# A change to a kernel

A Trainium2 kernel in Tile for eight cores. Each change is traced through the code before it is run; then its result is given, and at the end why.

## The inputs

From the reference program:

~~~python
kernel_name = 'mk_perceiver_d1_seqx_r4_cfb34f'
~~~

The reference program's inputs, by name, type and shape, before any split over the cores:

~~~text
x: bfloat16 [8, 64, 256]
ctx_1024: bfloat16 [8, 1601, 256]
L0_xattn_W_kv: bfloat16 [256, 512]
L0_xattn_W_q: bfloat16 [256, 256]
L0_xattn_W_proj: bfloat16 [256, 256]
L0_xattn_b_proj: bfloat16 [256]
L0_attn_Wq: bfloat16 [256, 256]
L0_attn_bq: bfloat16 [256]
L0_attn_Wk: bfloat16 [256, 256]
L0_attn_bk: bfloat16 [256]
L0_attn_Wv: bfloat16 [256, 256]
L0_attn_bv: bfloat16 [256]
L0_attn_Wo: bfloat16 [256, 256]
L0_attn_bo: bfloat16 [256]
L0_attn_layerscale: bfloat16 [256]
L0_ffn_Wg: bfloat16 [256, 1]
L0_ffn_Wq: bfloat16 [256, 256]
L0_ffn_Wk: bfloat16 [256, 256]
L0_ffn_Wv: bfloat16 [256, 256]
L0_ffn_Wo: bfloat16 [256, 256]
~~~

## The kernel

This version passes the check below.

~~~python
from contextlib import ExitStack
from concourse import bass, mybir
F32 = mybir.dt.float32
BF16 = mybir.dt.bfloat16
ALU = mybir.AluOpType
ACTF = mybir.ActivationFunctionType
AX = mybir.AxisListType
D = 256
NQ = 64
NT = 13
LAST = 65
EPS = 1e-5
CHUNKS = [(256, 512), (512, 1024), (1024, 1600)]
def input_shard_spec():
    every = ("core_a", "core_b", "hbm")
    return {"x": (every, None, None), "ctx_1024": (every, None, None)}
def kernel(tc, ins, outs):
    nc = tc.nc
    out = outs[0]
    V, S, P, T = nc.vector, nc.scalar, nc.gpsimd, nc.tensor
    with ExitStack() as es:
        cp = es.enter_context(tc.sbuf_pool(name="const", bufs=1))
        wp = es.enter_context(tc.sbuf_pool(name="work", bufs=2))
        ps_o = es.enter_context(tc.psum_pool(name="ps_o", bufs=1))
        ms = es.enter_context(ExitStack())
        ms.enter_context(tc.manual_schedule(engines={V.engine, S.engine, T.engine, P.engine, nc.sync.engine}))
        def load(eng, name, shape, src, dtype=BF16):
            t = cp.tile(shape, dtype, name=name)
            eng.dma_start(out=t[:], in_=src)
            return t
        def wload(eng, key, cols=256):
            return load(eng, "w_" + key, [128, 2, cols], ins[key][:, :].rearrange("(k p) f -> p k f", p=128))
        def col(eng, key):
            src = ins[key]
            src = src[:, :].rearrange("f o -> (f o)") if len(src.shape) == 2 else src[:]
            return load(eng, "c_" + key, [128, 2], src.rearrange("(k p) -> p k", p=128))
        cen = cp.tile([128, 2, D], BF16, name="cen")
        ident = cp.tile([128, 128], BF16, name="ident")
        zt = cp.tile([128, 512], BF16, name="zt")
        hm = cp.tile([128, 2, 4], F32, name="hm")
        on256 = cp.tile([128, 128], BF16, name="on256")
        ones = cp.tile([128, 128], BF16, name="ones")
        vaug = cp.tile([128, NT, 8, 33], BF16, name="vaug")
        V.memset(zt[:], 0.0)
        V.memset(cen[:], -1.0 / 256)
        V.memset(ident[:], 0.0)
        sy = nc.sync
        ctxT = cp.tile([128, 2, NT * 128], BF16, name="ctxT")
        xT = cp.tile([128, 2, NQ], BF16, name="xT")
        wkv = cp.tile([128, 2, 512], BF16, name="wkv")
        kvsrc = ins["L0_xattn_W_kv"][:, :].rearrange("(k p) f -> p k f", p=128)
        ctx0 = ins["ctx_1024"]
        sy.dma_start_transpose(out=xT[:], in_=ins["x"][0, :, :])
        c0 = load(S, "c0", [128, 2, D], ctx0[0, 0:256, :].rearrange("(t p) f -> p t f", p=128))
        P.dma_start(out=wkv[:, :, 0:256], in_=kvsrc[:, :, 0:256])
        wq = wload(S, "L0_xattn_W_q")
        S.preload_act_table_set("natural_log_exp_and_others")
        S.dma_start(out=wkv[:, :, 256:512], in_=kvsrc[:, :, 256:512])
        for i, (lo, hi) in enumerate(CHUNKS):
            sy.dma_start_transpose(out=ctxT[:, :, lo:hi], in_=ctx0[0, lo:hi, :])
        sy.dma_start(out=ctxT[:, :, 1600], in_=ctx0[0, 1600, :].rearrange("(k p) -> p k", p=128))
        craw = cp.tile([128, 6, D], BF16, name="craw")
        sy.dma_start_transpose(out=craw[:, 0:2, :], in_=ins["L0_attn_Wq"][:, :])
        sy.dma_start_transpose(out=craw[:, 2:4, :], in_=ins["L0_attn_Wk"][:, :])
        woT = cp.tile([128, 2, D], BF16, name="woT")
        sy.dma_start_transpose(out=woT[:], in_=ins["L0_attn_Wo"][:, :])
        lsrow = ins["L0_attn_layerscale"][:].rearrange("(o f) -> o f", o=1)
        lsb = load(sy, "lsb", [128, D], lsrow.broadcast_to([128, D]))
        bvc = col(sy, "L0_attn_bv")
        sy.dma_start(out=craw[:, 4:6, :], in_=ins["L0_xattn_W_proj"][:, :].rearrange("(k p) f -> p k f", p=128))
        wproj = craw[:, 4:6, :]
        x_sb = cp.tile([128, D], BF16, name="x_sb")
        V.memset(x_sb[NQ:128, :], 0.0)
        rows = cp.tile([128, D], BF16, name="rows")
        V.memset(rows[:], 0.0)
        for i, key in enumerate(("L0_xattn_b_proj", "L0_attn_bq", "L0_attn_bk", "L0_attn_bo")):
            sy.dma_start(out=rows[i : i + 1, :], in_=ins[key][:].rearrange("(o f) -> o f", o=1))
        rscale = cp.tile([4, D], BF16, name="rscale")
        V.memset(rscale[:], 1.0)
        sy.dma_start(out=rscale[3:4, :], in_=lsrow)
        wgc = col(sy, "L0_ffn_Wg")
        sy.dma_start(out=x_sb[0:NQ, :], in_=ins["x"][0, :, :])
        bvB = cp.tile([128, 2, 128], BF16, name="bvB")
        awv = wload(sy, "L0_attn_Wv")
        fwq = wload(sy, "L0_ffn_Wq")
        fwk = wload(sy, "L0_ffn_Wk")
        fwv = wload(sy, "L0_ffn_Wv")
        fwo = wload(sy, "L0_ffn_Wo")
        V.memset(hm[:], 0.25)
        V.memset(on256[:], 1.0 / 256)
        V.memset(ones[:], 1.0)
        V.memset(vaug[:, :, :, 32:33], 1.0)
        P.affine_select(out=cen[:], in_=cen[:], pattern=[[128, 2], [-1, D]], compare_op=ALU.not_equal, fill=255.0 / 256, base=0, channel_multiplier=1)
        P.affine_select(out=ident[:], in_=ident[:], pattern=[[-1, 128]], compare_op=ALU.not_equal, fill=1.0, base=0, channel_multiplier=1)
        P.affine_select(out=hm[:], in_=hm[:], pattern=[[-64, 2], [-16, 4]], compare_op=ALU.is_ge, fill=0.0, base=0, channel_multiplier=1)
        P.affine_select(out=hm[:], in_=hm[:], pattern=[[64, 2], [16, 4]], compare_op=ALU.is_ge, fill=0.0, base=15, channel_multiplier=-1)
        hm4 = cp.tile([128, 4], F32, name="hm4")
        P.tensor_tensor(out=hm4[:], in0=hm[:, 0, :], in1=hm[:, 1, :], op=ALU.add)
        hmq = cp.tile([128, 4, NQ], BF16, name="hmq")
        V.tensor_copy(out=hmq[:], in_=hm4[:].unsqueeze(2).broadcast_to([128, 4, NQ]))
        hm2 = cp.tile([128, 2], F32, name="hm2")
        P.tensor_tensor(out=hm2[:], in0=hm4[:, 0:2], in1=hm4[:, 2:4], op=ALU.add)
        hm2q = cp.tile([128, 2, NQ], BF16, name="hm2q")
        P.tensor_copy(out=hm2q[:], in_=hm2[:].unsqueeze(2).broadcast_to([128, 2, NQ]))
        main = ExitStack()
        ps_w = main.enter_context(tc.psum_pool(name="ps_w", bufs=3))
        ps_s = main.enter_context(tc.psum_pool(name="ps_s", bufs=2))
        warm = ps_s.tile([128, 1024], F32, name="warm", tag="sp")
        def spin(n):
            for i in range(n):
                T.matmul(warm[:, (i % 2) * 512 : (i % 2) * 512 + 512], lhsT=zt[:, 0:128], rhs=zt[:], start=True, stop=True)
        spin(5)
        kt = cp.tile([128, 2, NT * 128], BF16, name="kt")
        po = ps_o.tile([128, 8, 33], F32, name="po", tag="po")
        qbd = cp.tile([128, 2, 4, NQ], BF16, name="qbd")
        def rows_of(t):
            return LAST if t == 12 else 128
        def kproj(t, eng=None, two=True, between=None):
            n = 256 if two else rows_of(t)
            kp = ps_w.tile([128, 2, 256], F32, name="kp", tag="w")
            for h in range(2):
                for k in range(2):
                    T.matmul(kp[:, h, :n], lhsT=wkv[:, k, h * 128 : (h + 1) * 128], rhs=ctxT[:, k, t * 128 : t * 128 + n], start=k == 0, stop=k == 1)
                if between is not None and h == 0:
                    between()
            (eng or V.tensor_copy)(out=kt[:, :, t * 128 : t * 128 + n], in_=kp[:, :, :n])
        def vproj(tt):
            vp = ps_w.tile([128, 2, 256], F32, name="vp", tag="w")
            for i, t in enumerate(tt):
                n = rows_of(t)
                for k in range(2):
                    T.matmul(vp[:n, i, :], lhsT=ctxT[:, k, t * 128 : t * 128 + n], rhs=wkv[:, k, 256:512], start=k == 0, stop=k == 1)
            for i, t in enumerate(tt):
                n = rows_of(t)
                V.tensor_copy(
                    out=vaug[:n, t, :, 0:32].rearrange("p h (j d) -> p h j d", j=2),
                    in_=vp[:n, i, :].rearrange("p (j h d) -> p h j d", j=2, h=8),
                )
        def scores(t):
            n = rows_of(t)
            sp = ps_s.tile([128, 1024], F32, name="sp", tag="sp")
            for h in range(2):
                for r in range(2):
                    sl = slice(64 * r, 64 * r + 64)
                    T.matmul(
                        sp[:n, r * 512 : (r + 1) * 512].rearrange("p (i h q) -> p h i q", i=4, h=2)[:, h],
                        lhsT=kt[sl, h, t * 128 : t * 128 + n],
                        rhs=qbd[sl, h, :, :],
                        start=True,
                        stop=True,
                        tile_position=(64 * r, 0),
                        skip_group_check=True,
                    )
            pt = wp.tile([128, 8, 2, NQ], BF16, name="pt", bufs=10)
            S.activation(out=pt[:n].rearrange("p a h q -> p (a h q)"), in_=sp[:n, :], func=ACTF.Exp)
            return pt
        def av(t, pt):
            n = rows_of(t)
            for p in range(8):
                T.matmul(po[:, p, :], lhsT=pt[:n, p, :, :].rearrange("p a b -> p (a b)"), rhs=vaug[:n, t, p, :], start=False, stop=t == NT - 1 and p == 7, skip_group_check=True)
        xcp = ps_w.tile([128, 2, NQ], F32, name="xcp", tag="w")
        for e in range(2):
            for k in range(2):
                T.matmul(xcp[:, e, :], lhsT=cen[:, k, e * 128 : (e + 1) * 128], rhs=xT[:, k, :], start=k == 0, stop=k == 1)
        c0p = ps_s.tile([128, 2, 8, 128], BF16, name="c0p", tag="sp")
        for t in range(2):
            for k in range(2):
                T.transpose(out=c0p[:, t, k, :], in_=c0[:, t, k * 128 : (k + 1) * 128], identity=ident[:])
        xsq = wp.tile([128, 2, NQ], BF16, name="xsq")
        S.activation(out=xsq[:], in_=xcp[:], func=ACTF.Square)
        xcb0 = wp.tile([128, 2, NQ], BF16, name="xcb0")
        V.tensor_copy(out=xcb0[:], in_=xcp[:])
        S.copy(out=ctxT[:, :, 0:128], in_=c0p[:, 0, 0:2, :])
        V.tensor_copy(out=ctxT[:, :, 128:256], in_=c0p[:, 1, 0:2, :])
        var0 = ps_w.tile([128, NQ], F32, name="var0", tag="w")
        for k in range(2):
            T.matmul(var0[:], lhsT=on256[:], rhs=xsq[:, k, :], start=k == 0, stop=k == 1)
        T.matmul(po[:].rearrange("p a b -> p (a b)"), lhsT=zt[:, 0:128], rhs=zt[:, 0:264], start=True, stop=False, skip_group_check=True)
        ln0 = wp.tile([128, NQ], F32, name="ln0")
        S.activation(out=ln0[:], in_=var0[:], func=ACTF.Ln, bias=EPS)
        rb0 = wp.tile([128, NQ], F32, name="rb0")
        S.activation(out=rb0[:], in_=ln0[:], func=ACTF.Exp, scale=-0.5)
        qps = ps_w.tile([128, 2, NQ], F32, name="qps", tag="w")
        def queries():
            for h in range(2):
                for k in range(2):
                    T.matmul(qps[:, h, :], lhsT=wq[:, k, h * 128 : (h + 1) * 128], rhs=xcb0[:, k, :], start=k == 0, stop=k == 1)
        queries()
        kproj(0, S.copy, False)
        kproj(1, S.copy, False)
        qn0 = wp.tile([128, 2, NQ], BF16, name="qn0")
        V.tensor_tensor(out=qn0[:], in0=qps[:], in1=rb0[:].unsqueeze(1).broadcast_to([128, 2, NQ]), op=ALU.mult)
        for h in range(2):
            V.tensor_tensor(out=qbd[:, h], in0=qn0[:, h].unsqueeze(1).broadcast_to([128, 4, NQ]), in1=hmq[:], op=ALU.mult)
        wov = cp.tile([128, 2, D], BF16, name="wov")
        bvo = cp.tile([128, D], BF16, name="bvo")
        vo = cp.tile([128, D], BF16, name="vo")
        voc = cp.tile([128, D], BF16, name="voc")
        aTT = cp.tile([128, 128], BF16, name="aTT")
        aT = cp.tile([128, 2, 128], BF16, name="aT")
        onT = cp.tile([128, 3, NQ], BF16, name="onT")
        ks = cp.tile([128, 3, NQ], BF16, name="ks")
        kn = cp.tile([128, 3, NQ], BF16, name="kn")
        for t_ in (bvo, vo, voc, aTT, aT, onT, ks, kn):
            P.memset(t_[:], 0.0)
        ident2 = cp.tile([128, NQ], F32, name="ident2")
        P.tensor_tensor(out=ident2[:], in0=ident[:, 0:NQ], in1=ident[:, NQ:128], op=ALU.add)
        tri = cp.tile([128, NQ], F32, name="tri")
        P.memset(tri[:], 1e-30)
        for g in range(2):
            sl = slice(64 * g, 64 * g + 64)
            P.affine_select(out=tri[sl], in_=tri[sl], pattern=[[-1, NQ]], compare_op=ALU.is_gt, fill=0.0, base=0, channel_multiplier=1)
        def fused(ps_u):
            pp = ps_u.tile([128, 2, D], F32, name="wov_ps", tag="u4")
            for d in range(2):
                for k in range(2):
                    T.matmul(pp[:, d, :], lhsT=awv[:, k, d * 128 : (d + 1) * 128], rhs=wols[:, k, :], start=k == 0, stop=k == 1)
            return pp
        def fused_bias():
            pb = ps_o.tile([128, D], F32, name="bvo_ps", tag="po")
            for k in range(2):
                T.matmul(pb[:], lhsT=bvB[:, k, :], rhs=wols[:, k, :], start=k == 0, stop=k == 1)
            return pb
        rowc = cp.tile([128, D], BF16, name="rowc")
        P.memset(rowc[:], 0.0)
        rowqk = cp.tile([128, 2, D], BF16, name="rowqk")
        P.memset(rowqk[:], 0.0)
        std = cp.tile([128, 128], BF16, name="std")
        P.memset(std[:], 0.0)
        sqa = cp.tile([128, 3, NQ], BF16, name="sqa")
        P.memset(sqa[:], 0.0)
        sqe = cp.tile([128, 3, NQ], BF16, name="sqe")
        sel = cp.tile([128, 4, 128], BF16, name="sel")
        P.tensor_copy(out=sel[:], in_=ident[:, 0:4].unsqueeze(2).broadcast_to([128, 4, 128]))
        cw = cp.tile([128, 6, D], BF16, name="cw")
        csum = cp.tile([128, 6], F32, name="csum")
        def centre(i):
            sl = slice(2 * i, 2 * i + 2)
            if i == 0:
                half = cp.tile([128, 2, 128], F32, name="half")
                P.tensor_tensor(out=half[:], in0=craw[:, sl, 0:128], in1=craw[:, sl, 128:256], op=ALU.add)
                w = 64
                while w:
                    P.tensor_tensor(out=half[:, :, 0:w], in0=half[:, :, 0:w], in1=half[:, :, w : 2 * w], op=ALU.add)
                    w //= 2
                P.tensor_scalar(out=csum[:, sl], in0=half[:, :, 0], scalar1=-1.0 / 256, scalar2=0.0, op0=ALU.mult, op1=ALU.add)
                P.tensor_tensor(out=cw[:, sl, :], in0=craw[:, sl, :], in1=csum[:, sl].unsqueeze(2).broadcast_to([128, 2, D]), op=ALU.add)
                return
            V.reduce_sum(out=csum[:, sl], in_=craw[:, sl, :], axis=AX.X)
            V.tensor_scalar(out=csum[:, sl], in0=csum[:, sl], scalar1=-1.0 / 256, scalar2=None, op0=ALU.mult)
            P.tensor_tensor(out=cw[:, sl, :], in0=craw[:, sl, :], in1=csum[:, sl].unsqueeze(2).broadcast_to([128, 2, D]), op=ALU.add)
        def centre_rows():
            rsum = cp.tile([4, 1], F32, name="rsum")
            V.reduce_sum(out=rsum[:], in_=rows[0:4, :], axis=AX.X)
            V.tensor_scalar(out=rsum[:], in0=rsum[:], scalar1=-1.0 / 256, scalar2=None, op0=ALU.mult)
            P.tensor_tensor(out=rowc[0:4, :], in0=rows[0:4, :], in1=rsum[:].broadcast_to([4, D]), op=ALU.add)
        wqT, wkT, wprc = cw[:, 0:2, :], cw[:, 2:4, :], cw[:, 4:6, :]
        centre(0)
        wols = cp.tile([128, 2, D], BF16, name="wols")
        P.tensor_tensor(out=wols[:], in0=woT[:], in1=lsb[:].unsqueeze(1).broadcast_to([128, 2, D]), op=ALU.mult)
        wgB = cp.tile([128, 2, 128], BF16, name="wgB")
        P.tensor_copy(out=bvB[:], in_=bvc[:].unsqueeze(2).broadcast_to([128, 2, 128]))
        P.tensor_copy(out=wgB[:], in_=wgc[:].unsqueeze(2).broadcast_to([128, 2, 128]))
        pts = {}
        def sc_(*tt):
            for t in tt:
                pts[t] = scores(t)
        def av_(t):
            av(t, pts.pop(t))
        kproj(2, None, False)
        sc_(0, 1)
        kproj(3, None, False)
        vproj([0, 1])
        sc_(2)
        kproj(4)
        vproj([2, 3])
        av_(0)
        sc_(3, 4)
        kproj(6)
        vproj([4, 5])
        av_(1)
        sc_(5, 6)
        kproj(8)
        vproj([6, 7])
        av_(2)
        P.tensor_tensor(out=rows[0:4, :], in0=rows[0:4, :], in1=rscale[:], op=ALU.mult)
        sc_(7, 8)
        kproj(10)
        centre(1)
        kproj(12, None, False)
        vproj([8, 9])
        centre_rows()
        sc_(9, 10)
        vproj([10, 11])
        vproj([12])
        centre(2)
        av_(3)
        for i in range(2):
            P.tensor_scalar(out=rowqk[0:4, i, :], in0=rowc[0:4, :], scalar1=ident[0:4, 1 + i : 2 + i], scalar2=0.0, op0=ALU.mult, op1=ALU.add)
        every = cp.tile([NQ, 8, D], BF16, name="every")
        parts = [slice(0, 24), slice(24, 64)]
        gather = ExitStack()
        cc = gather.enter_context(tc.collective(replica_groups=[list(range(8))], shared_outs=[every[sl] for sl in parts], sems=2))
        sc_(11, 12)
        for t in range(4, 12):
            av_(t)
        main.close()
        av_(12)
        mine = cp.tile([NQ, D], BF16, name="mine")
        okc = cp.tile([128, 2], BF16, name="okc")
        okn = cp.tile([1, 1], mybir.dt.int32, name="okn")
        def within(l, i):
            cl = wp.tile([128, 8], F32, name="cl")
            V.tensor_scalar(out=cl[:], in0=l, scalar1=1e-18, scalar2=1e18, op0=ALU.max, op1=ALU.min)
            V.scalar_tensor_tensor(out=cl[:], in0=cl[:], scalar=1.0, in1=l, op0=ALU.mult, op1=ALU.is_equal, accum_out=okc[:, i : i + 1])
        def finish(slow, po):
            pools = ExitStack()
            ps_t = pools.enter_context(tc.psum_pool(name="ps_t", bufs=1, reuse_waits="tile"))
            xtok = ps_t.tile([128, D], F32, name="xtok")
            xct_bank = ps_t.tile([128, 512], F32, name="xct_bank")
            xct = xct_bank[:, 0 : 2 * NQ].rearrange("p (a b) -> p a b", a=2)
            def idle(bank, n):
                if not slow:
                    for i in range(n):
                        T.matmul(bank, lhsT=zt[:, 0:128], rhs=zt[:, 0 : bank.shape[1]], start=True, stop=True, skip_group_check=True)
            xct_f = xct[:].rearrange("p a b -> p (a b)")
            early = ExitStack()
            ps_u = early.enter_context(tc.psum_pool(name="ps_u", bufs=1, reuse_waits="tile"))
            def add(o, lhsT, rhs, start=False):
                T.matmul(o, lhsT=lhsT, rhs=rhs, start=start, stop=False, skip_group_check=True)
            def bias(i):
                add(xtok[:], sel[:, i, :], rows[:])
                for e in range(2):
                    add(xct[:, e, :], rowc[:, e * 128 : (e + 1) * 128], sel[:, i, 0:NQ])
            add(xtok[:], ident[:], x_sb[:], start=True)
            add(xct_f, zt[:, 0:128], zt[:, 0:128], start=True)
            for e in range(2):
                for k in range(2):
                    add(xct[:, e, :], cen[:, k, e * 128 : (e + 1) * 128], xT[:, k, :])
            bias(0)
            bias(3)
            ri = wp.tile([128, 8], F32, name="ri")
            on = wp.tile([128, 8, 16], BF16, name="on")
            V.reciprocal(out=ri[:], in_=po[:, :, 32])
            for j in range(2):
                sl = slice(64 * j, 64 * j + 64)
                V.tensor_tensor(out=on[sl], in0=po[sl, :, 16 * j : 16 * j + 16], in1=ri[sl, :].unsqueeze(2).broadcast_to([64, 8, 16]), op=ALU.mult)
            tp = ps_u.tile([128, 128], BF16, name="onT_ps", tag="u1")
            T.transpose(out=tp[:], in_=on[:].rearrange("p a b -> p (a b)"), identity=ident[:])
            V.tensor_copy(out=onT[:, 0:2, :].rearrange("p a b -> p (a b)"), in_=tp[:])
            if not slow:
                within(po[:, :, 32], 0)
                wov_ps = fused(ps_u)
            for e in range(2):
                for j in range(2):
                    add(xct[:, e, :], wprc[:, j, e * 128 : (e + 1) * 128], onT[:, j, :])
            if not slow:
                bvo_ps = fused_bias()
            S.activation(out=sqa[:, 0:2, :], in_=xct[:], func=ACTF.Square)
            V.tensor_copy(out=aT[:, :, 0:NQ], in_=xct[:])
            P.tensor_scalar(out=sqe[:], in0=sqa[:], scalar1=EPS, scalar2=0.0, op0=ALU.mult, op1=ALU.add)
            flat = lambda ap: ap.rearrange("p a b -> p (a b)")
            var = ps_u.tile([128, NQ + 1], F32, name="var_a", tag="u1")
            for k in range(2):
                T.matmul(var[:, 0:NQ], lhsT=on256[:], rhs=sqa[:, k, :], start=k == 0, stop=k == 1)
            for k in range(2):
                T.matmul(var[:, NQ : NQ + 1], lhsT=flat(sqa[:, k : k + 2, :]), rhs=on256[:, 0:1], start=k == 0, stop=k == 1)
            us = []
            for i, w in enumerate((wqT, wkT)):
                u = ps_u.tile([128, 2 * NQ], F32, name="u%d" % i, tag="u%d" % (2 + i))
                for e in range(2):
                    for k in range(2):
                        T.matmul(u[:, e * NQ : (e + 1) * NQ], lhsT=w[:, k, e * 128 : (e + 1) * 128], rhs=aT[:, k, 0:NQ], start=e + k == 0, stop=False, skip_group_check=True)
                us.append(u)
            lnv = wp.tile([128, NQ + 1], F32, name="lnv")
            S.activation(out=lnv[:], in_=var[:], func=ACTF.Ln, bias=EPS)
            S.activation(out=std[:, 0:NQ], in_=lnv[:, 0:NQ], func=ACTF.Exp, scale=0.5)
            rca = wp.tile([128, 1], F32, name="rca")
            S.activation(out=rca[:], in_=lnv[:, NQ : NQ + 1], func=ACTF.Exp, scale=-0.5)
            for i, u in enumerate(us):
                for e in range(2):
                    T.matmul(u[:, e * NQ : (e + 1) * NQ], lhsT=rowqk[:, i, e * 128 : (e + 1) * 128], rhs=std[:, 0:NQ], start=False, stop=True, skip_group_check=True)
            if not slow:
                V.tensor_copy(out=wov[:], in_=wov_ps[:])
                V.tensor_copy(out=bvo[0:1, :], in_=bvo_ps[0:1, :])
            uq, uk = us
            qs, qn = [wp.tile([128, 2 * NQ], BF16, name=nm) for nm in ("aq", "aqs")]
            S.activation(out=qn[:], in_=uq[:], func=ACTF.Square)
            S.activation(out=flat(kn[:, 0:2, :]), in_=uk[:], func=ACTF.Square)
            V.tensor_copy(out=qs[:], in_=uq[:])
            V.tensor_copy(out=flat(ks[:, 0:2, :]), in_=uk[:])
            nrm = ps_u.tile([128, NQ + 1], F32, name="nrm", tag="u0")
            for e in range(2):
                T.matmul(nrm[:, 0:NQ], lhsT=on256[:], rhs=sqe[:, e, :], start=e == 0, stop=False)
            for e in range(2):
                T.matmul(nrm[:, 0:NQ], lhsT=on256[:], rhs=qn[:, e * NQ : (e + 1) * NQ], start=False, stop=e == 1)
            for e in range(2):
                T.matmul(nrm[:, NQ : NQ + 1], lhsT=flat(sqe[:, e : e + 2, :]), rhs=on256[:, 0:1], start=e == 0, stop=False)
            for e in range(2):
                T.matmul(nrm[:, NQ : NQ + 1], lhsT=flat(kn[:, e : e + 2, :]), rhs=on256[:, 0:1], start=False, stop=e == 1)
            vo_ps = ps_o.tile([128, D], F32, name="vo_ps", tag="po")
            T.matmul(vo_ps[:], lhsT=std[:], rhs=bvo[:], start=True, stop=False)
            for k in range(2):
                T.matmul(vo_ps[:], lhsT=aT[:, k, :], rhs=wov[:, k, :], start=False, stop=k == 1)
            sc = ps_u.tile([128, NQ], F32, name="sc", tag="u1")
            for e in range(2):
                T.matmul(sc[:], lhsT=flat(ks[:, e : e + 2, :]), rhs=qs[:, e * NQ : (e + 1) * NQ], start=e == 0, stop=e == 1)
            for j in range(2):
                add(xtok[:], onT[:, j : j + 2, :].rearrange("p a b -> p (a b)"), wproj[:, j, :])
            if not slow:
                spare = ps_u.tile([128, 512], F32, name="spare", tag="u4")
                idle(spare[:], 4)
            lnr = wp.tile([NQ, NQ + 1], F32, name="lnr")
            S.activation(out=lnr[:], in_=nrm[0:NQ, :], func=ACTF.Ln, bias=EPS * EPS)
            rr = wp.tile([NQ, NQ + 1], F32, name="rr")
            S.activation(out=rr[:], in_=lnr[:], func=ACTF.Exp, scale=-0.5)
            vos = wp.tile([NQ, 1], F32, name="vos")
            S.activation(out=vo[0:NQ, :], in_=vo_ps[0:NQ, :], func=ACTF.Copy, scale=rca[0:NQ, :], accum_out=vos[:])
            z = wp.tile([NQ, NQ], F32, name="z")
            V.scalar_tensor_tensor(out=z[:], in0=sc[0:NQ, :], scalar=rr[:, NQ : NQ + 1], in1=rr[:, 0:NQ], op0=ALU.mult, op1=ALU.mult)
            V.tensor_scalar(out=vos[:], in0=vos[:], scalar1=1.0 / 256, scalar2=None, op0=ALU.mult)
            V.tensor_scalar(out=voc[0:NQ, :], in0=vo_ps[0:NQ, :], scalar1=rca[0:NQ, :], scalar2=vos[:], op0=ALU.mult, op1=ALU.subtract)
            ez = wp.tile([NQ, NQ], F32, name="ez")
            S.activation(out=ez[:], in_=z[:], func=ACTF.Exp, scale=-1.0 / 16, bias=4.1588830833596715)
            e1 = wp.tile([NQ, NQ], F32, name="e1")
            S.activation(out=e1[:], in_=ez[:], func=ACTF.Ln, bias=1.0)
            S.activation(out=aTT[0:NQ, 0:NQ], in_=e1[:], func=ACTF.Exp, scale=-1.0)
            for e in range(2):
                add(xct[:, e, :], voc[:, e * 128 : (e + 1) * 128], aTT[:, 0:NQ])
            add(xtok[:], aTT[:], vo[:])
            if not slow:
                idle(spare[:], 1)
            sq = wp.tile([128, 2, NQ], BF16, name="sq")
            S.activation(out=sq[:], in_=xct[:], func=ACTF.Square)
            xcb = wp.tile([128, 2, NQ], BF16, name="xcb")
            S.copy(out=xcb[:], in_=xct[:])
            xlo = wp.tile([128, 2, NQ], BF16, name="xlo")
            sqd = wp.tile([128, 2, 2, NQ], BF16, name="sqd")
            V.tensor_copy(out=sqd[:], in_=sq[:].unsqueeze(2).broadcast_to([128, 2, 2, NQ]))
            V.tensor_tensor(out=xlo[:], in0=xct[:], in1=xcb[:], op=ALU.subtract)
            var = ps_u.tile([128, NQ], F32, name="var_f", tag="u0")
            for k in range(2):
                T.matmul(var[:], lhsT=on256[:], rhs=sq[:, k, :], start=k == 0, stop=k == 1)
            lnv = wp.tile([128, NQ], F32, name="lnv_f")
            S.activation(out=lnv[:], in_=var[:], func=ACTF.Ln, bias=EPS)
            rb = wp.tile([128, NQ], F32, name="rb_f")
            S.activation(out=rb[:], in_=lnv[:], func=ACTF.Exp, scale=-0.5)
            gp = ps_u.tile([128, NQ], F32, name="gp", tag="u1")
            fk = ps_u.tile([128, 2, NQ], F32, name="fk", tag="u3")
            fq = ps_u.tile([128, 2, NQ], F32, name="fq", tag="u2")
            for g in range(2):
                for k in range(2):
                    T.matmul(fk[:, g, :], lhsT=fwk[:, k, g * 128 : (g + 1) * 128], rhs=xcb[:, k, :], start=k == 0, stop=k == 1)
            varc = ps_u.tile([128, 1], F32, name="varc", tag="u4")
            for k in range(2):
                T.matmul(varc[:], lhsT=sqd[:, k, :, :].rearrange("p a b -> p (a b)"), rhs=on256[:, 0:1], start=k == 0, stop=k == 1)
            for i, xx in enumerate((xcb, xlo)):
                for k in range(2):
                    T.matmul(gp[:], lhsT=wgB[:, k, :], rhs=xx[:, k, :], start=i + k == 0, stop=i + k == 2)
            for g in range(2):
                for k in range(2):
                    T.matmul(fq[:, g, :], lhsT=fwq[:, k, g * 128 : (g + 1) * 128], rhs=xcb[:, k, :], start=k == 0, stop=k == 1)
            if not slow:
                fv = ps_o.tile([128, 128], F32, name="fv", tag="po")
                for g in range(2):
                    for k in range(2):
                        T.matmul(fv[64 * g : 64 * g + 64, :], lhsT=xcb[:, k, :], rhs=fwv[:, k, g * 128 : (g + 1) * 128], start=k == 0, stop=k == 1, skip_group_check=True)
            else:
                fv = ps_o.tile([NQ, D], F32, name="fv", tag="po")
                for k in range(2):
                    T.matmul(fv[:], lhsT=xcb[:, k, :], rhs=fwv[:, k, :], start=k == 0, stop=k == 1)
            idle(xct_bank[:], 1)
            km = wp.tile([128, 2, 2, NQ], BF16, name="fkm")
            kT = wp.tile([128, 2, NQ], BF16, name="fkT")
            V.tensor_copy(out=kT[:], in_=fk[:])
            P.tensor_tensor(
                out=km[:],
                in0=kT[:].unsqueeze(2).broadcast_to([128, 2, 2, NQ]),
                in1=hm2q[:].rearrange("p (o i) q -> p o i q", o=1).broadcast_to([128, 2, 2, NQ]),
                op=ALU.mult,
            )
            zr = wp.tile([128, NQ], F32, name="zr")
            V.tensor_tensor(out=zr[:], in0=gp[:], in1=rb[:], op=ALU.mult)
            qT = wp.tile([128, 2, NQ], BF16, name="fqT")
            V.tensor_tensor(out=qT[:], in0=fq[:], in1=rb[:].unsqueeze(1).broadcast_to([128, 2, NQ]), op=ALU.mult)
            rc = wp.tile([128, 1], F32, name="rc")
            S.activation(out=rc[:], in_=varc[:], func=ACTF.Ln, bias=EPS)
            S.activation(out=rc[:], in_=rc[:], func=ACTF.Exp, scale=-0.5)
            yr = wp.tile([128, NQ], F32, name="yr")
            S.activation(out=yr[:], in_=zr[:], func=ACTF.Exp, scale=-1.0)
            if not slow:
                fvr = wp.tile([128, 8, 17], BF16, name="fvr")
                S.activation(out=fvr[:, :, 0:16], in_=fv[:].rearrange("p (h d) -> p h d", d=16), func=ACTF.Copy, scale=rc[:])
            early.close()
            ps_f = pools.enter_context(tc.psum_pool(name="ps_f", bufs=1, reuse_waits="tile"))
            s4 = ps_f.tile([128, 4, 512], F32, name="s4", tag="s4")
            if not slow:
                fp_ = wp.tile([128, 4, 2, NQ], BF16, name="fp_")
                for g in range(2):
                    for i in range(2):
                        for j in range(4):
                            T.matmul(
                                s4[64 * g : 64 * g + 64, j, i * NQ : (i + 1) * NQ],
                                lhsT=km[32 * j : 32 * j + 32, g, i, :],
                                rhs=qT[32 * j : 32 * j + 32, g, :],
                                start=True,
                                stop=True,
                                tile_position=(32 * j, 64 * g),
                                skip_group_check=True,
                            )
                idle(xct_bank[:], 3)
                S.activation(out=fp_[:].rearrange("p j i q -> p j (i q)"), in_=s4[:, :, 0:128], func=ACTF.Exp, scale=rc[:])
            else:
                rb2 = wp.tile([128, 2, NQ], F32, name="rb2")
                V.tensor_copy(out=rb2[:], in_=rb[:].unsqueeze(1).broadcast_to([128, 2, NQ]))
                for j in range(4):
                    for i in range(2):
                        for g in range(2):
                            T.matmul(
                                s4[64 * g : 64 * g + 64, j, i * NQ : (i + 1) * NQ],
                                lhsT=qT[32 * j : 32 * j + 32, g, :],
                                rhs=km[32 * j : 32 * j + 32, g, i, :],
                                start=True,
                                stop=True,
                                tile_position=(32 * j, 64 * g),
                                skip_group_check=True,
                            )
            V.tensor_scalar(out=yr[:], in0=yr[:], scalar1=1.0, scalar2=3e38, op0=ALU.add, op1=ALU.min)
            junk = wp.tile([128, NQ], F32, name="junk")
            yc = wp.tile([128, 1], F32, name="yc")
            V.scalar_tensor_tensor(out=junk[:], in0=yr[:], scalar=1.0, in1=ident2[:], op0=ALU.mult, op1=ALU.mult, accum_out=yc[:])
            if not slow:
                V.tensor_tensor(out=fvr[:, :, 16], in0=fvr[:, :, 15], in1=fvr[:, :, 15], op=ALU.is_equal)
            rank = wp.tile([128, 1], F32, name="rank")
            V.scalar_tensor_tensor(out=junk[:], in0=yr[:], scalar=yc[:], in1=tri[:], op0=ALU.subtract, op1=ALU.is_lt, accum_out=rank[:])
            lim = 31.5
            if not slow:
                fvm = wp.tile([128, 8 * 17], BF16, name="fvm")
                V.scalar_tensor_tensor(out=fvm[:], in0=rank[:].broadcast_to([128, 136]), scalar=lim, in1=fvr[:].rearrange("p a b -> p (a b)"), op0=ALU.is_lt, op1=ALU.mult)
                fvm = fvm[:].rearrange("p (a b) -> p a b", b=17)
            else:
                mr = wp.tile([128, 1], F32, name="mr")
                V.tensor_scalar(out=mr[:], in0=rank[:], scalar1=lim, scalar2=rc[:], op0=ALU.is_lt, op1=ALU.mult)
                fvs = wp.tile([NQ, 16, 17], BF16, name="fvs")
                V.tensor_scalar(out=fvs[:, :, 0:16], in0=fv[:].rearrange("p (h d) -> p h d", d=16), scalar1=mr[0:NQ, :], scalar2=None, op0=ALU.mult)
                V.tensor_scalar(out=fvs[:, :, 16], in0=rank[0:NQ, :].broadcast_to([NQ, 16]), scalar1=lim, scalar2=None, op0=ALU.is_lt)
            gm = wp.tile([128, 1], F32, name="gm")
            V.reciprocal(out=gm[:], in_=yc[:])
            V.tensor_scalar(out=gm[:], in0=rank[:], scalar1=lim, scalar2=gm[:], op0=ALU.is_lt, op1=ALU.mult)
            if not slow:
                fo = ps_f.tile([128, 8, 17], F32, name="fo", tag="fo")
                for p in range(8):
                    for g in range(2):
                        sl = slice(64 * g, 64 * g + 64)
                        T.matmul(fo[sl, p, :], lhsT=fp_[sl, p // 2, p % 2, :], rhs=fvm[sl, p, :], start=True, stop=True, tile_position=(64 * g, 64 * g), skip_group_check=True)
            else:
                mcol = wp.tile([NQ, 128], BF16, name="mcol")
                V.tensor_scalar(out=mcol[:], in0=rank[0:NQ, :].broadcast_to([NQ, 128]), scalar1=lim, scalar2=None, op0=ALU.is_lt)
                mps = ps_f.tile([128, NQ], BF16, name="mps", tag="fo")
                T.transpose(out=mps[:], in_=mcol[:], identity=ident[:NQ, :NQ])
                mrow = wp.tile([128, NQ], F32, name="mrow")
                V.tensor_scalar(out=mrow[:], in0=mps[:], scalar1=1e30, scalar2=-1e30, op0=ALU.mult, op1=ALU.add)
                lg = wp.tile([128, 8, NQ], F32, name="lg")
                wide = [128, 8, NQ]
                V.tensor_tensor(
                    out=lg[:].rearrange("p (j i) k -> p j (i k)", i=2),
                    in0=s4[:, :, 0:128],
                    in1=rb2[:].rearrange("p (o i) k -> p o (i k)", o=1).broadcast_to([128, 4, 128]),
                    op=ALU.mult,
                )
                V.tensor_tensor(out=lg[:], in0=lg[:], in1=mrow[:].unsqueeze(1).broadcast_to(wide), op=ALU.add)
                mx = wp.tile([128, 8], F32, name="mx")
                V.reduce_max(out=mx[:], in_=lg[:], axis=AX.X)
                V.tensor_tensor(out=lg[:], in0=lg[:], in1=mx[:].unsqueeze(2).broadcast_to(wide), op=ALU.subtract)
                fps = wp.tile([128, 8, NQ], BF16, name="fps")
                S.activation(out=fps[:], in_=lg[:], func=ACTF.Exp)
                ptp = ps_f.tile([NQ, 8, 128], BF16, name="ptp", tag="s4")
                for p in range(8):
                    T.transpose(out=ptp[:, p, :], in_=fps[:, p, :], identity=ident[:])
                pts_ = wp.tile([NQ, 8, 128], BF16, name="pts_")
                V.tensor_copy(out=pts_[:], in_=ptp[:])
                fo = ps_f.tile([128, 8, 17], F32, name="fo", tag="fo")
                for p in range(8):
                    for g in range(2):
                        T.matmul(fo[64 * g : 64 * g + 64, p, :], lhsT=pts_[:, p, 64 * g : 64 * g + 64], rhs=fvs[:, g * 8 + p, :], start=True, stop=True, tile_position=(0, 64 * g), skip_group_check=True)
            idle(xct_bank[:], 3)
            fri = wp.tile([128, 8], F32, name="fri")
            V.reciprocal(out=fri[:], in_=fo[:, :, 16])
            fon = wp.tile([128, 8, 16], BF16, name="fon")
            V.scalar_tensor_tensor(out=fon[:], in0=fo[:, :, 0:16], scalar=gm[:], in1=fri[:].unsqueeze(2).broadcast_to([128, 8, 16]), op0=ALU.mult, op1=ALU.mult)
            if not slow:
                within(fo[:, :, 16], 1)
            tp = ps_o.tile([128, 128], BF16, name="fonT_ps", tag="po")
            T.transpose(out=tp[:], in_=fon[:].rearrange("p a b -> p (a b)"), identity=ident[:])
            V.tensor_copy(out=flat(onT[:, 0:2, :]), in_=tp[:])
            if not slow:
                okp = ps_f.tile([128, 1], F32, name="okp", tag="s4")
                for i in range(2):
                    T.matmul(okp[:], lhsT=ones[:], rhs=okc[:, i : i + 1], start=i == 0, stop=i == 1)
                V.tensor_copy(out=okn[:], in_=okp[0:1, :])
                idle(xct_bank[:], 1)
            for j in range(2):
                T.matmul(xtok[:], lhsT=flat(onT[:, j : j + 2, :]), rhs=fwo[:, j, :], start=False, stop=j == 1, skip_group_check=True)
            S.copy(out=mine[:], in_=xtok[0:NQ, :])
            pools.close()
        def exact_cross_attention():
            with tc.psum_pool(name="ps_x", bufs=1) as ps_x:
                px_o = ps_o.tile([128, 8, 33], F32, name="px_o", tag="po")
                for p in range(8):
                    r, i = divmod(p, 4)
                    sl = slice(64 * r, 64 * r + 64)
                    sx = ps_x.tile([128, 2048], F32, name="sx", tag="sx")
                    for h in range(2):
                        for c0 in range(0, 1601, 512):
                            w = min(512, 1601 - c0)
                            T.matmul(sx[64 * h : 64 * h + 64, c0 : c0 + w], lhsT=qbd[sl, h, i, :], rhs=kt[sl, h, c0 : c0 + w], start=True, stop=True, tile_position=(64 * r, 64 * h), skip_group_check=True)
                    nm = wp.tile([128, 1], F32, name="nm")
                    V.reduce_max(out=nm[:], in_=sx[:, 0:1601], axis=AX.X)
                    V.tensor_scalar(out=nm[:], in0=nm[:], scalar1=-1.0, scalar2=None, op0=ALU.mult)
                    px = wp.tile([128, 1601], BF16, name="px", bufs=1)
                    S.activation(out=px[:], in_=sx[:, 0:1601], func=ACTF.Exp, bias=nm[:])
                    tx = ps_x.tile([128, NT, 128], BF16, name="tx", tag="tx")
                    for t in range(NT):
                        T.transpose(out=tx[: rows_of(t), t, :], in_=px[:, 128 * t : 128 * t + rows_of(t)], identity=ident[:])
                    qx = wp.tile([128, NT, 128], BF16, name="qx", bufs=1)
                    V.tensor_copy(out=qx[:, 0:12, :], in_=tx[:, 0:12, :])
                    V.tensor_copy(out=qx[:LAST, 12, :], in_=tx[:LAST, 12, :])
                    for t in range(NT):
                        n = rows_of(t)
                        T.matmul(px_o[:, p, :], lhsT=qx[:n, t, :], rhs=vaug[:n, t, p, :], start=t == 0, stop=t == NT - 1, skip_group_check=True)
            return px_o
        finish(False, po)
        good = nc.values_load(okn[:], min_val=0, max_val=4096)
        with tc.If(good != 2048, preferred_fallthrough_block=False):
            finish(True, exact_cross_attention())
        for sl, recv in zip(parts, cc.sems):
            cc.remote_dma_broadcast_einops(every[sl], mine[sl], remote_sem=recv, repeat="R p f -> S p R f")
        for sl, recv in zip(parts, cc.sems):
            cc.wait_inc(recv, 16, acquire=[every[sl]])
        gather.close()
        for sl, eng in zip(parts[::-1], (nc.sync, S)):
            eng.dma_start(out=out[:, sl, :].rearrange("b q d -> q b d"), in_=every[sl])
~~~

## The check

Each version is built for the chip and then run in the instruction-level simulator with its race detector on. The run must end, and the outputs must be finite and agree with the reference within bounds. A version can fail by a data race, a semaphore race, a deadlock, NaN or inf, wrong values, a read of memory that it has not written, or a refusal by the build. The simulator fills memory that was never written with NaN and refuses most reads of bytes that still belong to an earlier tile. Tile gives a tile its slot at its first write; tiles of one tag take their slots in the order in which the code first writes them, while other ready work may be reordered; a deadlock over slots is found when the kernel is built.

## Change 1, to the kernel above

~~~diff
--- before.py
+++ after.py
@@ -162,20 +162,21 @@
         for e in range(2):
             for k in range(2):
                 T.matmul(xcp[:, e, :], lhsT=cen[:, k, e * 128 : (e + 1) * 128], rhs=xT[:, k, :], start=k == 0, stop=k == 1)
-        c0p = ps_s.tile([128, 2, 8, 128], BF16, name="c0p", tag="sp")
-        for t in range(2):
-            for k in range(2):
-                T.transpose(out=c0p[:, t, k, :], in_=c0[:, t, k * 128 : (k + 1) * 128], identity=ident[:])
+        c0p = [p_.tile([128, 2, 128], BF16, name="c0p", tag=tag) for p_, tag in ((ps_w, "w"), (ps_s, "sp"))]
+        def transposed(t):
+            for k in range(2):
+                T.transpose(out=c0p[t][:, k, :], in_=c0[:, t, k * 128 : (k + 1) * 128], identity=ident[:])
+        transposed(0)
         xsq = wp.tile([128, 2, NQ], BF16, name="xsq")
         S.activation(out=xsq[:], in_=xcp[:], func=ACTF.Square)
         xcb0 = wp.tile([128, 2, NQ], BF16, name="xcb0")
         V.tensor_copy(out=xcb0[:], in_=xcp[:])
-        S.copy(out=ctxT[:, :, 0:128], in_=c0p[:, 0, 0:2, :])
-        V.tensor_copy(out=ctxT[:, :, 128:256], in_=c0p[:, 1, 0:2, :])
+        S.copy(out=ctxT[:, :, 0:128], in_=c0p[0][:])
+        V.tensor_copy(out=ctxT[:, :, 128:256], in_=c0p[1][:])
         var0 = ps_w.tile([128, NQ], F32, name="var0", tag="w")
         for k in range(2):
             T.matmul(var0[:], lhsT=on256[:], rhs=xsq[:, k, :], start=k == 0, stop=k == 1)
-        T.matmul(po[:].rearrange("p a b -> p (a b)"), lhsT=zt[:, 0:128], rhs=zt[:, 0:264], start=True, stop=False, skip_group_check=True)
+        transposed(1)
         ln0 = wp.tile([128, NQ], F32, name="ln0")
         S.activation(out=ln0[:], in_=var0[:], func=ACTF.Ln, bias=EPS)
         rb0 = wp.tile([128, NQ], F32, name="rb0")
@@ -269,6 +270,7 @@
             av(t, pts.pop(t))
         kproj(2, None, False)
         sc_(0, 1)
+        T.matmul(po[:].rearrange("p a b -> p (a b)"), lhsT=zt[:, 0:128], rhs=zt[:, 0:264], start=True, stop=False, skip_group_check=True)
         kproj(3, None, False)
         vproj([0, 1])
         sc_(2)
~~~

### Trace

1. The diff, hunk by hunk.
 - `c0p` was one tile `[128, 2, 8, 128]` BF16 on `ps_s`/"sp". It becomes a list of two `[128, 2, 128]` BF16 tiles: `c0p[0]` on `ps_w`/"w" and `c0p[1]` on `ps_s`/"sp".
 - The four transposes become `transposed(t)`, two per call. `transposed(0)` is called at once.
 - `S.copy` reads `c0p[0][:]` and `V.tensor_copy` reads `c0p[1][:]`.
 - The zeroing matmul on `po` leaves its place after `var0`; `transposed(1)` stands there.
 - The zeroing matmul reappears after `sc_(0, 1)`.

2. PSUM space. `ps_w` has 3 slots of `[128, 2, 256]` F32, 2 KiB or one bank each. `ps_s` has 2 slots of 4 KiB, two banks each. `ps_o` has one bank. The sum is 3 + 4 + 1 = 8 banks. The new tiles hold 2 × 128 × 2 = 512 bytes per partition and raise no tag's maximum, so the total stays at 8.

3. Operands. `T.transpose(out=c0p[t][:, k, :], in_=c0[:, t, k*128:(k+1)*128], identity=ident[:])` has BF16 input and output, 128 by 128. For k=0 the bytes are 0..255, for k=1 256..511: unit step and even length. The Trainium skill's PSUM page says such a transpose then puts each element at its own address. The reads `c0p[0][:]` are `[128, 2, 128]`, matching `ctxT[:, :, 0:128]`. Shapes are legal.

4. Slots of tag "w". First writes run xcp (slot 0), c0p[0] (1), var0 (2), qps (0 again), then kp of `kproj(0)` (1) and kp of `kproj(1)` (2). qps needs xcp released: its readers are the Square on S and the `xcb0` copy on V. The kp of `kproj(0)` needs `S.copy` of c0p[0] done, and `kproj(1)` needs `ln0`'s read of var0. S issues Square, copy, Ln, Exp, then the kp copies, so these releases by themselves close no cycle.

5. The moved zeroing of `po`. Does any accumulation reach `po` first? The first `av_` is `av_(0)`, after `vproj([2, 3])`; `sc_(0, 1)` and the new matmul come earlier on the same engine. It has `start=True` over 264 columns, 8 × 33, so bits and data are set for the bank before `start=False` matmuls add. Both sides of the sum stay ordered on TensorE.

6. Who writes `c0p[0]` before its read? `transposed(0)` traces two transposes into it, and `S.copy(out=ctxT[:, :, 0:128], in_=c0p[0][:])` follows. That half is a normal write-then-read pair.

7. Who writes `c0p[1]` before its read? The text in order is: `transposed(0)`; `S.activation(... xcp ... Square)`; `V.tensor_copy(out=xcb0[:], in_=xcp[:])`; `S.copy(... c0p[0][:])`; `V.tensor_copy(out=ctxT[:, :, 128:256], in_=c0p[1][:])`; the two `var0` matmuls; only then `transposed(1)`. Defining `transposed` emits nothing; the body runs at the call. The two calls are t=0 and t=1, and t=1 comes after the copy. So at the copy, `c0p[1]` has had no write at all.

8. Could dependency tracking turn this into the intended order? Dependencies come from the access history as traced: a read followed by a write is a write-after-read, so the transposes of t=1 would wait for the copy, not the reverse. V and T are also in `manual_schedule`, and nothing there makes a later writer an earlier one. A tile gets its slot at its first write, so at the read `c0p[1]` does not even have a slot of its own. The "sp" ring so far holds only `warm` in slot 0, written by `spin(5)` through the old tile name. Whatever bytes the copy would reach, slot 1 never written or slot 0 still `warm`'s, they are not the transposed rows.

9. Does anything else fill `ctxT[:, :, 128:256]`? `CHUNKS` starts at 256 and the last DMA fills column 1600, so this copy is the only writer. `kproj(1)` and `vproj([0, 1])` read those columns, so the bad bytes would feed keys and values of context rows 128..255. NaN there would spread to scores, but the read itself comes first.

10. Weighing. The slot, shape and `po` checks close. The unwritten read of `c0p[1]` stands on every schedule, since text order fixes it. A builder that rejects the slotless tile, or a cycle over the slot, would be other ways to report the same cause; the likeliest is a refusal to read a tile that has not been written. The forecast is a failure by reading unwritten memory.

Verdict before the run: it reads memory that it has not written, or goes out of bounds (chance of passing: 3 in 100).

### Result

The version read memory that it had not written, or went out of bounds.

~~~text
concourse.bass_interp.WorkerFailure: Worker process crashed during simulation: 1 (exit code 1), 2 (exit code 1), 3 (exit code 1), 4 (exit code 1), 5 (exit code 1), 6 (exit code 1), 7 (exit code 1), 8 (exit code 1)
Worker 1 raised RuntimeError: Attempt to read data for psum tensor c0p_206 (id: 5) accessed memory that's uninitialized
(The other workers' errors are in this exception's `raised`, and on stderr.)
~~~

## Trying a fix

Step 7 already found this fault. The message's `c0p_206` is the PSUM tile `c0p[1]`, read uninitialized by `V.tensor_copy(out=ctxT[:, :, 128:256], in_=c0p[1][:])` ahead of `transposed(1)`. The copy must follow that call; moving the copy keeps the later place that the change gave the transposes.

~~~diff
--- before.py
+++ after.py
@@ -173,9 +173,9 @@
         V.tensor_copy(out=xcb0[:], in_=xcp[:])
         S.copy(out=ctxT[:, :, 0:128], in_=c0p[0][:])
-        V.tensor_copy(out=ctxT[:, :, 128:256], in_=c0p[1][:])
         var0 = ps_w.tile([128, NQ], F32, name="var0", tag="w")
         for k in range(2):
             T.matmul(var0[:], lhsT=on256[:], rhs=xsq[:, k, :], start=k == 0, stop=k == 1)
         transposed(1)
+        V.tensor_copy(out=ctxT[:, :, 128:256], in_=c0p[1][:])
         ln0 = wp.tile([128, NQ], F32, name="ln0")
         S.activation(out=ln0[:], in_=var0[:], func=ACTF.Ln, bias=EPS)
~~~

Both transposes of `c0p[1]` now precede its copy, and `kproj(1)` still comes after that copy. VectorE keeps its order: `xcb0`, this copy, then `qn0`. The "sp" slots run `warm`, `c0p[1]`, then the scores, so each reuse waits only for an earlier reader. The total stays at eight banks, and `po` is zeroed before `av_(0)`. A second fault hidden behind the first read remains possible but unlikely. Chance of passing: 93 in 100.

The patched version passed the check.

The run confirms that the build and the simulator accept the copy of `c0p[1]` once it follows `transposed(1)`; the patched version was not run on a chip. The patch cures the fault and adds no order beyond the needed write before read. It keeps the split tiles, the later transposes and the moved zeroing of `po`, none of which a run tested alone, and gives up only the copy's place before the `var0` matmuls. One sentence of the try is false in a detail: "each reuse waits only for an earlier reader". Nothing reads `warm`, so the scores tile that takes its slot waits for the matmuls of `spin(5)`, which are writes that come earlier on TensorE. The finding that the "sp" slots form no cycle stands.

## Why change 1 failed

The deciding rule is how Tile tracks dependencies, by each tile's access history as traced: a read depends on the writers traced before it, and a later write can only wait for the read. In the kernel before the change, the loop over `t in range(2)` issued all four transposes before either copy.

A chip would be harmed too (not run): the Trainium skill's PSUM page says data persists across executes, so leftover bank contents would enter `ctxT[:, :, 128:256]`.

The trace in hindsight. Step 7 decided it. Step 5 is false in one detail: "so bits and data are set for the bank". The matmul writes 264 of the bank's 512 fp32 columns; by the Trainium skill's PSUM page the other 248 have their bits cleared and their data kept. The 8 × 33 = 264 columns of `po` are covered, so its finding holds. Step 8 left open which bytes the copy would reach, and step 10 a refusal by the builder or a cycle over the slot; the message settles that the build ended and that the bytes counted as uninitialized. The recounts of 8 banks, 512 bytes and the "w" slot order hold. The moved `po` zeroing passed in the simulator as part of the patched version.

To carry over. When inline writes become a helper that is called once per part, list each call and each reader in code order, and check that the call filling a given tile comes before the first instruction that reads that tile.
